# Attention stage: block transposes of X moved from the tensor engine to 16-bit DMA transposes, with the value tiles halved to make room

A Trainium2 kernel in Tile, reviewed for correctness before it was run.

## The reference

~~~python
import numpy as np
import jax
import jax.numpy as jnp
def _softmax(x, axis=-1):
    return jax.nn.softmax(x, axis=axis)
def _gelu(x):
    return jax.nn.gelu(x, approximate=True)
def _silu(x):
    return jax.nn.silu(x)
def _sigmoid(x):
    return jax.nn.sigmoid(x)
def _layernorm(x, axis=-1, eps=1e-05):
    m = jnp.mean(x, axis=axis, keepdims=True)
    v = jnp.var(x, axis=axis, keepdims=True)
    return (x - m) / jnp.sqrt(v + eps)
def _scatter_add(tgt, idx, src, axis=0):
    return tgt.at[idx].add(src)
def _segment_sum(src, seg, n):
    return jax.ops.segment_sum(src, seg, n)
kernel_name = 'mk_decoder_postln_d1_seqx_r4_db32fb'
def setup_inputs(seed: int=0):
    np.random.seed(seed)
    _w = jnp.asarray
    def _rec_inputs():
        import jax
        import jax.numpy as jnp
        _rk = jax.random.key(seed)
        x = -9.806e-05 + 1 * jax.random.normal(jax.random.fold_in(_rk, 1), (8, 256, 256), jnp.float32)
        _lenS = 256 - jax.random.randint(jax.random.fold_in(_rk, 7), (8,), 0, max(1, 256 // 4) + 1, jnp.int32)
        _lenS2 = 120 - jax.random.randint(jax.random.fold_in(_rk, 8), (8,), 0, max(1, 120 // 4) + 1, jnp.int32)
        _ctx_1024P = jax.random.normal(jax.random.fold_in(_rk, 11), (8, 16, 256), jnp.float32)
        _ctx_1024c = jax.random.dirichlet(jax.random.fold_in(_rk, 511), 0.3 * jnp.ones((16,), jnp.float32), (8, 120))
        _ctx_1024t = jnp.einsum('bsk,bkd->bsd', _ctx_1024c, _ctx_1024P)
        _ctx_1024t = _ctx_1024t * jax.lax.rsqrt(jnp.mean(jnp.square(_ctx_1024t)) + 1e-12) * 0.953939
        ctx_1024 = -1.52775e-05 + 0.999936 * (_ctx_1024t + 0.3 * jax.random.normal(jax.random.fold_in(_rk, 611), (8, 120, 256), jnp.float32))
        return (x, ctx_1024)
    x, ctx_1024 = _rec_inputs()
    def _L0_attn_setup():
        import jax, jax.numpy as jnp
        import numpy as np
        DIM = 256
        HEADS = 16
        HEAD_DIM = 64
        key = jax.random.key(seed)
        ks = jax.random.split(key, 6)
        inner = HEADS * HEAD_DIM
        s = 0.02
        return {'x': jax.random.normal(ks[0], (2, 512, DIM), dtype=jnp.float32), 'Wq': jax.random.normal(ks[1], (DIM, inner), dtype=jnp.float32) * s, 'Wk': jax.random.normal(ks[2], (DIM, inner), dtype=jnp.float32) * s, 'Wv': jax.random.normal(ks[3], (DIM, inner), dtype=jnp.float32) * s, 'Wo': jax.random.normal(ks[4], (inner, DIM), dtype=jnp.float32) * s, 'bo': jax.random.normal(ks[5], (DIM,), dtype=jnp.float32) * s}
    _L0_attn_all = _L0_attn_setup()
    _L0_attn_in = {k: v for k, v in _L0_attn_all.items() if k in ('Wq', 'Wk', 'Wv', 'Wo', 'bo')}
    del _L0_attn_all
    def _L0_xattn_setup():
        import jax, jax.numpy as jnp
        import numpy as np
        D = 256
        NUM_ITERS = 3
        EPS = 1e-06
        SCALE = D ** (-0.5)
        def rmsnorm(x, w, eps=EPS):
            return x * jax.lax.rsqrt(jnp.mean(x * x, axis=-1, keepdims=True) + eps) * w
        def gru_cell(x, h, wih, whh, bih, bhh):
            gx = x @ wih.T + bih
            gh = h @ whh.T + bhh
            xr, xz, xn = jnp.split(gx, 3, axis=-1)
            hr, hz, hn = jnp.split(gh, 3, axis=-1)
            r = jax.nn.sigmoid(xr + hr)
            z = jax.nn.sigmoid(xz + hz)
            n = jnp.tanh(xn + r * hn)
            return (1.0 - z) * n + z * h
        key = jax.random.key(seed)
        ks = jax.random.split(key, 8)
        B, K, M, d = (8, 64, 1024, D)
        w_std = d ** (-0.5)
        return {'slots': jax.random.normal(ks[0], (B, K, d), jnp.float32), 'P': jax.random.normal(ks[1], (B, M, d), jnp.float32), 'Wq': jax.random.normal(ks[2], (d, d), jnp.float32) * w_std, 'Wk': jax.random.normal(ks[3], (d, d), jnp.float32) * w_std, 'Wv': jax.random.normal(ks[4], (d, d), jnp.float32) * w_std, 'gru_wih': jax.random.normal(ks[5], (3 * d, d), jnp.float32) * w_std, 'gru_whh': jax.random.normal(ks[6], (3 * d, d), jnp.float32) * w_std, 'gru_bih': jnp.zeros((3 * d,), jnp.float32), 'gru_bhh': jnp.zeros((3 * d,), jnp.float32), 'slot_norm_w': jnp.ones((d,), jnp.float32), 'input_norm_w': jnp.ones((d,), jnp.float32)}
    _L0_xattn_all = _L0_xattn_setup()
    _L0_xattn_in = {k: v for k, v in _L0_xattn_all.items() if k in ('Wq', 'Wk', 'Wv', 'gru_wih', 'gru_whh', 'gru_bih', 'gru_bhh', 'slot_norm_w', 'input_norm_w')}
    del _L0_xattn_all
    def _L0_ffn_setup():
        import jax, jax.numpy as jnp
        import numpy as np
        TOP_K = 2
        def _mlp(x, w1, b1, w2, b2):
            h = jax.nn.gelu(jnp.einsum('bsd,di->bsi', x, w1) + b1)
            return jnp.einsum('bsi,id->bsd', h, w2) + b2
        key = jax.random.key(seed)
        ks = jax.random.split(key, 8)
        B, S, D, I, E = (2, 512, 256, 1024, 8)
        s_in = 1.0 / np.sqrt(D)
        s_mid = 1.0 / np.sqrt(I)
        return {'x': jax.random.normal(ks[0], (B, S, D), jnp.float32), 'gate_w': jax.random.normal(ks[1], (D, E), jnp.float32) * s_in, 'gate_b': jnp.zeros((E,), jnp.float32), 'sh_w1': jax.random.normal(ks[2], (D, I), jnp.float32) * s_in, 'sh_b1': jnp.zeros((I,), jnp.float32), 'sh_w2': jax.random.normal(ks[3], (I, D), jnp.float32) * s_mid, 'sh_b2': jnp.zeros((D,), jnp.float32), 'ew1': jax.random.normal(ks[4], (E, D, I), jnp.float32) * s_in, 'eb1': jnp.zeros((E, I), jnp.float32), 'ew2': jax.random.normal(ks[5], (E, I, D), jnp.float32) * s_mid, 'eb2': jnp.zeros((E, D), jnp.float32)}
    _L0_ffn_all = _L0_ffn_setup()
    _L0_ffn_in = {k: v for k, v in _L0_ffn_all.items() if k in ('gate_w', 'gate_b', 'sh_w1', 'sh_b1', 'sh_w2', 'sh_b2', 'ew1', 'eb1', 'ew2', 'eb2')}
    del _L0_ffn_all
    return {'x': x, 'ctx_1024': ctx_1024, 'L0_attn_Wq': _L0_attn_in['Wq'], 'L0_attn_Wk': _L0_attn_in['Wk'], 'L0_attn_Wv': _L0_attn_in['Wv'], 'L0_attn_Wo': _L0_attn_in['Wo'], 'L0_attn_bo': _L0_attn_in['bo'], 'L0_xattn_Wq': _L0_xattn_in['Wq'], 'L0_xattn_Wk': _L0_xattn_in['Wk'], 'L0_xattn_Wv': _L0_xattn_in['Wv'], 'L0_xattn_gru_wih': _L0_xattn_in['gru_wih'], 'L0_xattn_gru_whh': _L0_xattn_in['gru_whh'], 'L0_xattn_gru_bih': _L0_xattn_in['gru_bih'], 'L0_xattn_gru_bhh': _L0_xattn_in['gru_bhh'], 'L0_xattn_slot_norm_w': _L0_xattn_in['slot_norm_w'], 'L0_xattn_input_norm_w': _L0_xattn_in['input_norm_w'], 'L0_ffn_gate_w': _L0_ffn_in['gate_w'], 'L0_ffn_gate_b': _L0_ffn_in['gate_b'], 'L0_ffn_sh_w1': _L0_ffn_in['sh_w1'], 'L0_ffn_sh_b1': _L0_ffn_in['sh_b1'], 'L0_ffn_sh_w2': _L0_ffn_in['sh_w2'], 'L0_ffn_sh_b2': _L0_ffn_in['sh_b2'], 'L0_ffn_ew1': _L0_ffn_in['ew1'], 'L0_ffn_eb1': _L0_ffn_in['eb1'], 'L0_ffn_ew2': _L0_ffn_in['ew2'], 'L0_ffn_eb2': _L0_ffn_in['eb2']}
def reference(x, ctx_1024, L0_attn_Wq, L0_attn_Wk, L0_attn_Wv, L0_attn_Wo, L0_attn_bo, L0_xattn_Wq, L0_xattn_Wk, L0_xattn_Wv, L0_xattn_gru_wih, L0_xattn_gru_whh, L0_xattn_gru_bih, L0_xattn_gru_bhh, L0_xattn_slot_norm_w, L0_xattn_input_norm_w, L0_ffn_gate_w, L0_ffn_gate_b, L0_ffn_sh_w1, L0_ffn_sh_b1, L0_ffn_sh_w2, L0_ffn_sh_b2, L0_ffn_ew1, L0_ffn_eb1, L0_ffn_ew2, L0_ffn_eb2):
    import jax
    import jax.numpy as jnp
    def _L0_attn_ref(x, Wq, Wk, Wv, Wo, bo):
        import jax, jax.numpy as jnp
        import numpy as np
        DIM = 256
        HEADS = 16
        HEAD_DIM = 64
        N, S, _ = x.shape
        scale = 1.0 / np.sqrt(HEAD_DIM).astype(np.float32)
        q = (x @ Wq).reshape(N, S, HEADS, HEAD_DIM).transpose(0, 2, 1, 3)
        k = (x @ Wk).reshape(N, S, HEADS, HEAD_DIM).transpose(0, 2, 1, 3)
        v = (x @ Wv).reshape(N, S, HEADS, HEAD_DIM).transpose(0, 2, 1, 3)
        logits = jnp.einsum('nhid,nhjd->nhij', q, k) * scale
        causal = 1000000000.0 * (jnp.tril(jnp.ones((S, S), dtype=logits.dtype)) - 1.0)
        logits = logits + causal[None, None, :, :]
        attn = jax.nn.softmax(logits, axis=-1)
        out = jnp.einsum('nhij,nhjd->nhid', attn, v)
        out = out.transpose(0, 2, 1, 3).reshape(N, S, HEADS * HEAD_DIM)
        return out @ Wo + bo
    def _L0_xattn_ref(slots, P, Wq, Wk, Wv, gru_wih, gru_whh, gru_bih, gru_bhh, slot_norm_w, input_norm_w):
        import jax, jax.numpy as jnp
        import numpy as np
        D = 256
        NUM_ITERS = 3
        EPS = 1e-06
        SCALE = D ** (-0.5)
        def rmsnorm(x, w, eps=EPS):
            return x * jax.lax.rsqrt(jnp.mean(x * x, axis=-1, keepdims=True) + eps) * w
        def gru_cell(x, h, wih, whh, bih, bhh):
            gx = x @ wih.T + bih
            gh = h @ whh.T + bhh
            xr, xz, xn = jnp.split(gx, 3, axis=-1)
            hr, hz, hn = jnp.split(gh, 3, axis=-1)
            r = jax.nn.sigmoid(xr + hr)
            z = jax.nn.sigmoid(xz + hz)
            n = jnp.tanh(xn + r * hn)
            return (1.0 - z) * n + z * h
        Pn = rmsnorm(P, input_norm_w)
        k_proj = Pn @ Wk.T
        v_proj = Pn @ Wv.T
        for _ in range(NUM_ITERS):
            sn = rmsnorm(slots, slot_norm_w)
            q_proj = sn @ Wq.T
            scores = jnp.einsum('bkd,bmd->bkm', q_proj, k_proj) * SCALE
            attn = jax.nn.softmax(scores, axis=-2)
            attn = attn / (jnp.sum(attn, axis=-1, keepdims=True) + EPS)
            updates = jnp.einsum('bkm,bmd->bkd', attn, v_proj)
            slots = gru_cell(updates, slots, gru_wih, gru_whh, gru_bih, gru_bhh)
        return slots
    def _L0_ffn_ref(x, gate_w, gate_b, sh_w1, sh_b1, sh_w2, sh_b2, ew1, eb1, ew2, eb2):
        import jax, jax.numpy as jnp
        import numpy as np
        TOP_K = 2
        def _mlp(x, w1, b1, w2, b2):
            h = jax.nn.gelu(jnp.einsum('bsd,di->bsi', x, w1) + b1)
            return jnp.einsum('bsi,id->bsd', h, w2) + b2
        E = ew1.shape[0]
        router_probs = jax.nn.softmax(jnp.einsum('bsd,de->bse', x, gate_w) + gate_b, axis=-1)
        expert_values, expert_indices = jax.lax.top_k(router_probs, k=TOP_K)
        expert_values = expert_values / (jnp.sum(expert_values, axis=-1, keepdims=True) + 1e-09)
        h = jax.nn.gelu(jnp.einsum('bsd,edi->bsei', x, ew1) + eb1)
        all_outputs = jnp.einsum('bsei,eid->bsed', h, ew2) + eb2
        one_hot = jax.nn.one_hot(expert_indices, E, dtype=x.dtype)
        weights_E = (one_hot * expert_values[..., None]).sum(axis=2)
        moe_out = jnp.einsum('bse,bsed->bsd', weights_E, all_outputs)
        return x + _mlp(x, sh_w1, sh_b1, sh_w2, sh_b2) + moe_out
    x = _layernorm(x + _L0_attn_ref(x, L0_attn_Wq, L0_attn_Wk, L0_attn_Wv, L0_attn_Wo, L0_attn_bo), axis=-1)
    x = _layernorm(x + _L0_xattn_ref(x, ctx_1024, L0_xattn_Wq, L0_xattn_Wk, L0_xattn_Wv, L0_xattn_gru_wih, L0_xattn_gru_whh, L0_xattn_gru_bih, L0_xattn_gru_bhh, L0_xattn_slot_norm_w, L0_xattn_input_norm_w), axis=-1)
    x = _layernorm(x + _L0_ffn_ref(x, L0_ffn_gate_w, L0_ffn_gate_b, L0_ffn_sh_w1, L0_ffn_sh_b1, L0_ffn_sh_w2, L0_ffn_sh_b2, L0_ffn_ew1, L0_ffn_eb1, L0_ffn_ew2, L0_ffn_eb2), axis=-1)
    return x
_drawn_inputs = setup_inputs
def setup_inputs(seed=0):
    import zlib
    import numpy as np
    out = dict(_drawn_inputs(seed))
    spreads = {'L0_xattn_gru_bih': (0.0, 0.1),
     'L0_xattn_gru_bhh': (0.0, 0.1),
     'L0_xattn_slot_norm_w': (1.0, 0.2),
     'L0_xattn_input_norm_w': (1.0, 0.2),
     'L0_ffn_gate_b': (0.0, 0.1),
     'L0_ffn_sh_b1': (0.0, 0.1),
     'L0_ffn_sh_b2': (0.0, 0.1),
     'L0_ffn_eb1': (0.0, 0.35),
     'L0_ffn_eb2': (0.0, 0.1)}
    factors = {'L0_attn_Wq': 7.615, 'L0_attn_Wk': 7.924}
    for name, (base, spread) in spreads.items():
        noise = np.random.default_rng([zlib.crc32(name.encode()), seed]).standard_normal(out[name].shape)
        drawn = base * np.exp(spread * noise) if base else spread * noise
        out[name] = jnp.asarray(drawn.astype(out[name].dtype))
    for name, factor in factors.items():
        out[name] = (out[name] * factor).astype(out[name].dtype)
    return out
~~~

## The kernel before

This version passed the check below.

Parts that the change does not touch are left out, as marked.

~~~python
from contextlib import ExitStack
from functools import partial
import concourse.bass as bass
import concourse.tile as tile
from concourse import mybir
from concourse.bass import ds, ts
from concourse.masks import make_identity
from concourse._compat import with_exitstack
F32 = mybir.dt.float32
I32 = mybir.dt.int32
U16 = mybir.dt.uint16
AF = mybir.ActivationFunctionType
ALU = mybir.AluOpType
AX = mybir.AxisListType
B, S, D = 8, 256, 256
NT = B * S
MC = 120
H, HD = 16, 64
NE, FF = 8, 1024
P = 128
DC = D // P
BLK = 512
NBLK = NT // BLK
NSUB = BLK // P
BPB = BLK // S
NPAIR = H // 2
FC = FF // P
ITERS = 3
RT = 256
NSTEP = NT // RT
NPAIRT = 2 * NT // RT
NSINGLE = (2 * NT + NE * (P - 1)) // P - 2 * NPAIRT
NTILE = NPAIRT + NSINGLE
NRARE = 2
NOFTEN = NSINGLE - NRARE
TILES = [t for k in range(NOFTEN) for t in (2 * k, 2 * k + 1, NPAIRT + k)]
TILES += range(2 * NOFTEN, NPAIRT)
RARE = range(NTILE - NRARE, NTILE)
ROWS = NE * NT + RT
SHARED_FIRST = 4
NY = 16
LN_EPS = 1e-5
RMS_EPS = 1e-6
ATT_EPS = 1e-6
TOPK_EPS = 1e-9
NEG = -1e9
LNEXP = "natural_log_exp_and_others"
SIGTANH = "sigmoid_and_others"
# ... lines 49 to 72 left out
):
    nc = tc.nc
    const = ctx.enter_context(tc.tile_pool(name="const", bufs=1))
    act = ctx.enter_context(tc.tile_pool(name="act", bufs=1))
    stat = ctx.enter_context(tc.tile_pool(name="stat", bufs=4))
    pools = {}
    def big(name):
        return pools["big"].tile([P, 2, 512], F32, tag="big", name=name)
    def bank(name):
        return pools["bk"].tile([P, 512], F32, tag="bk", name=name)
# ... lines 83 to 89 left out
    X = [act.tile([P, NSUB, D], F32, tag=f"X{i}", name=f"X{i}") for i in range(NBLK)]
    XT = [act.tile([P, DC, BLK], F32, tag=f"XT{i}", name=f"XT{i}") for i in range(NBLK)]
    def load_x(i):
        nc.sync.dma_start(X[i], x[ts(i, BLK), :].rearrange("(n p) d -> p n d", p=P))
    ident = const.tile([P, P], F32, name="ident")
    make_identity(nc, ident)
    ones = const.tile([P, P], F32, name="ones")
    nc.vector.memset(ones, 1.0)
    eps_ln = const.tile([P, 1], F32, name="eps_ln")
    nc.vector.memset(eps_ln, LN_EPS)
    eps_rms = const.tile([P, 1], F32, name="eps_rms")
    nc.vector.memset(eps_rms, RMS_EPS)
    eps_att = const.tile([P, 1], F32, name="eps_att")
# ... lines 103 to 106 left out
    mask = const.tile([P, 384], F32, name="mask")
    nc.vector.memset(mask, 0.0)
    for c0 in (0, 256):
        nc.gpsimd.affine_select(
            out=mask[:, c0 : c0 + P],
            in_=mask[:, c0 : c0 + P],
# ... lines 113 to 118 left out
    rank = const.tile([P, NE], F32, name="rank")
    nc.gpsimd.iota(
        rank, pattern=[[-1, NE]], base=NE, channel_multiplier=0, allow_small_or_imprecise_dtypes=True
    )
    xd = tc.dram_tile([ROWS, D], F32, name="xd")
    yd = tc.dram_tile([ROWS, D], F32, name="yd")
    for h in range(2):
        nc.sync.dma_start(
            X[0][:, ts(h, NSUB // 2), :], x[ts(h, BLK // 2), :].rearrange("(n p) d -> p n d", p=P)
        )
    vec_sb = const.tile([P, vecs.shape[1]], F32, name="vec_sb")
    bo_sb = const.tile([P, D], F32, name="bo_sb")
    gate_sb = const.tile([P, DC, NE], F32, name="gate_sb")
# ... lines 132 to 137 left out
    xwq_sb = const.tile([P, DC, D], F32, name="xwq_sb")
    xwk_sb = const.tile([P, DC, D], F32, name="xwk_sb")
    xwv_sb = const.tile([P, DC, D], F32, name="xwv_sb")
    wih_sb = const.tile([P, DC, 3 * D], F32, name="wih_sb")
    whh_sb = const.tile([P, DC, 3 * D], F32, name="whh_sb")
    def load_stage2():
        for t, w in ((xwk_sb, xwk), (xwq_sb, xwq), (xwv_sb, xwv), (wih_sb, wihT), (whh_sb, whhT), (gate_sb, gate_w)):
            nc.sync.dma_start(t, w.rearrange("(c p) o -> p c o", p=P))
    cs = ctx.enter_context(tc.tile_pool(name="cs", bufs=1, side="right"))
    c_sb = cs.tile([MC, B, D], F32, name="c_sb")
    cr = cs.tile([MC, B], F32, name="cr")
    def context_normed(j):
        if 0 <= j < B:
            csq = cs.tile([MC, D], F32, tag="csq", name=f"csq_{j}")
# ... lines 152 to 155 left out
        if 0 <= b < B:
            nc.gpsimd.tensor_tensor(
                c_sb[:, b, :], c_sb[:, b, :], cr[:, b : b + 1].to_broadcast([MC, D]), ALU.mult
            )
    def load_shared():
        w1_sb = sh.tile([P, DC, FF], F32, name="sh1")
        w2_sb = sh.tile([P, FC, D], F32, name="sh2")
        nc.sync.dma_start(w1_sb, sh_w1.rearrange("(c p) f -> p c f", p=P))
        nc.sync.dma_start(w2_sb, sh_w2.rearrange("(c p) d -> p c d", p=P))
        return w1_sb, w2_sb
    def to_feature_major(i):
        for dc in range(DC):
            pt = bank(f"xt_{i}_{dc}")
            for n in range(NSUB):
                nc.tensor.transpose(pt[:, ts(n, P)], X[i][:, n, ts(dc, P)], ident)
            evac(XT[i][:, dc, :], pt)
    def moments(x, mv=None, parts=None):
        if mv is None:
            mv = stat.tile([P, NSUB, 2], F32, tag="mv", name="mv")
        for n in range(x.shape[1]) if parts is None else parts:
            st = stat.tile([P, 6], F32, tag="bnst", name="bnst")
# ... lines 177 to 179 left out
    def root(x, mv):
        k = x.shape[1]
        rstd = stat.tile([P, NSUB], F32, tag="rstd", name="rstd")[:, 0:k]
        power(rstd, mv[:, 0:k, 1], -0.5, bias=eps_ln)
        return rstd
    def refine(x, mv, rstd):
        k = x.shape[1]
        step = stat.tile([P, NSUB], F32, tag="step", name="step")[:, 0:k]
# ... lines 188 to 199 left out
    MV = {}
# ... lines 201 to 203 left out
    with (
        tc.tile_pool(name="a1", bufs=1) as a1,
        tc.tile_pool(name="a2", bufs=2) as a2,
        tc.tile_pool(name="a4", bufs=4) as a4,
        tc.manual_schedule(engines={mybir.EngineType.DVE, mybir.EngineType.Pool}),
    ):
        psum1 = ExitStack()
        ps_s = psum1.enter_context(tc.tile_pool(name="ps_s", bufs=3, space=bass.MemoryType.PSUM))
        ps_o = psum1.enter_context(tc.tile_pool(name="ps_o", bufs=2, space=bass.MemoryType.PSUM))
        ps_m = psum1.enter_context(tc.tile_pool(name="ps_m", bufs=3, space=bass.MemoryType.PSUM))
        pools["bk"] = ps_m
        wq_sb = a1.tile([P, DC, H * HD], F32, name="wq_sb")
        wk_sb = a1.tile([P, DC, H * HD], F32, name="wk_sb")
        wv_sb = a1.tile([P, DC, H * HD], F32, name="wv_sb")
        wo_sb = a1.tile([P, NPAIR, D], F32, name="wo_sb")
        for cols in (slice(0, 2 * P), slice(2 * P, H * HD)):
            for t, w in ((wq_sb, wq), (wk_sb, wk)):
                nc.scalar.dma_start(t[:, :, cols], w[:, cols].rearrange("(c p) o -> p c o", p=P))
        nc.sync.dma_start(wv_sb, wv.rearrange("(c p) o -> p c o", p=P))
        nc.scalar.preload_act_table_set(LNEXP)
        nc.sync.dma_start(bo_sb, rows[0:1, 0:D].to_broadcast([P, D]))
        for i in range(1, NBLK):
            load_x(i)
        nc.sync.dma_start(wo_sb, wo.rearrange("(c p) o -> p c o", p=P))
        nc.sync.dma_start(vec_sb, vecs)
        load_stage2()
        nc.sync.dma_start(c_sb, cx.rearrange("b m d -> m b d"))
        qk = {}
        V = [None] * NBLK
        OT = [None] * NBLK
        steps = [(i, pr, bi) for i in range(NBLK) for pr in range(NPAIR) for bi in range(BPB)]
        live = {}
        def project(g, which):
            i, pr = divmod(g, NPAIR)
            w = (wq_sb, wk_sb)[which]
            pq = bank(f"pq_{g}_{which}")
            for dc in range(DC):
                nc.tensor.matmul(pq, w[:, dc, ts(pr, P)], XT[i][:, dc, :], start=dc == 0, stop=dc == DC - 1)
            t = a4.tile([P, BLK], F32, tag=f"qk{which}", name=f"qk_{g}_{which}")
            nc.vector.tensor_copy(t, pq)
            qk[g, which] = t
        def values(i, n, hf):
            if V[i] is None:
                V[i] = a2.tile([P, NSUB, H * HD], F32, tag="v", name=f"v_{i}")
            pv = bank(f"pv_{i}_{n}_{hf}")
            for dc in range(DC):
                nc.tensor.matmul(
                    pv, XT[i][:, dc, ts(n, P)], wv_sb[:, dc, ts(hf, 512)], start=dc == 0, stop=dc == DC - 1
                )
            nc.vector.tensor_copy(V[i][:, n, ts(hf, 512)], pv)
        def scores(k):
            i, pr, bi = steps[k]
            g = i * NPAIR + pr
            qT, kT = qk[g, 0], qk[g, 1]
            t0 = bi * S
            pp = [ps_s.tile([P, 512], F32, tag="pp", name=f"pp_{k}_{h}") for h in range(2)]
            rows2 = [slice(h * HD, (h + 1) * HD) for h in range(2)]
            for h, r in enumerate(rows2):
                nc.tensor.matmul(pp[h][:, 0:P], qT[r, ds(t0, P)], kT[r, ds(t0, P)], start=True, stop=True)
            for h, r in enumerate(rows2):
                nc.tensor.matmul(pp[h][:, P:384], qT[r, ds(t0 + P, P)], kT[r, ds(t0, S)], start=True, stop=True)
            live[k] = pp
        seg = (slice(0, P), slice(P, 384))
        def least(k):
            pp = live.pop(k)
            sc = a4.tile([P, 2, 384], F32, tag="sc", name=f"sc_{k}")
            nmax = stat.tile([P, 2, 2], F32, tag="nmax", name="nmax")
            for h in range(2):
                for t in range(2):
                    nc.vector.tensor_tensor_reduce(
                        out=sc[:, h, seg[t]],
                        in0=pp[h][:, seg[t]],
                        in1=mask[:, seg[t]],
                        scale=-(HD**-0.5),
                        scalar=3.0e38,
                        op0=ALU.add,
# ... lines 280 to 282 left out
            sums = stat.tile([P, 2, 2], F32, tag="sums", name="sums")
# ... lines 284 to 294 left out
        def weigh(k):
            sc, sums = live[k]
            nc.vector.reciprocal(sums, sums)
            for t in range(2):
                w = seg[t].stop - seg[t].start
                nc.gpsimd.tensor_tensor(
                    sc[:, :, seg[t]],
                    sc[:, :, seg[t]],
# ... lines 303 to 305 left out
        def split(k):
            sc, sums = live.pop(k)
            n = 2 * 384
            planes = a2.tile([P, 2, n], U16, tag="planes", name=f"planes_{k}")
            words = sc.rearrange("p h c -> p (h c)").bitcast(U16).rearrange("p (n w) -> p w n", w=2)
            if steps[k][0] + 1 < NBLK:
                nc.scalar.copy(planes, words)
            else:
                nc.gpsimd.tensor_copy(planes[:, :, ts(1, n // 2)], words[:, :, ts(1, n // 2)])
                nc.scalar.copy(planes[:, :, ts(0, n // 2)], words[:, :, ts(0, n // 2)])
            turned = a2.tile([P, 2 * n // P, P], U16, tag="turned", name=f"turned_{k}")
            nc.sync.dma_start_transpose(turned, planes.rearrange("p w n -> p (w n)"))
            live[k] = turned
        def joined(k):
            turned = live.pop(k)
            pT = a2.tile([P, 2, 384], F32, tag="pT", name=f"pT_{k}")
            nc.vector.tensor_copy(
                pT.rearrange("p h c -> p (h c)").bitcast(U16).rearrange("p (n w) -> p w n", w=2),
                turned.rearrange("p (w c) q -> p w (c q)", w=2),
            )
            live[k] = pT
        def attend_values(k):
            i, pr, bi = steps[k]
            pT = live.pop(k)
            if OT[i] is None:
                OT[i] = a2.tile([P, NPAIR, BLK], F32, tag="ot", name=f"ot_{i}")
            po = ps_o.tile([P, 512], F32, tag="po", name=f"po_{k}")[:, 0:S]
            for c, q0 in ((0, 0), (1, P)):
                for h in range(2):
                    nc.tensor.matmul(
                        po[ts(h, HD), q0:S],
                        V[i][:, 2 * bi + c, ts(2 * pr + h, HD)],
                        pT[:, h, 0:S] if c == 0 else pT[:, h, S:384],
                        start=c == 0,
                        stop=c == 1,
                    )
            nc.scalar.copy(OT[i][:, pr, ts(bi, S)], po)
        def add_bo(i):
            nc.gpsimd.tensor_tensor(X[i], X[i], bo_sb.unsqueeze(1).to_broadcast([P, NSUB, D]), ALU.add)
        def outputs(i, n):
            py = bank(f"py_{i}_{n}")[:, 0:D]
            for pr in range(NPAIR):
                nc.tensor.matmul(py, OT[i][:, pr, ts(n, P)], wo_sb[:, pr, :], start=pr == 0, stop=pr == NPAIR - 1)
            nc.vector.tensor_tensor(X[i][:, n, :], py, X[i][:, n, :], ALU.add)
            MV[i] = moments(X[i], MV.get(i), (n,))
        def between(i, j):
            nxt, prev = i + 1 < NBLK, i > 0
            if nxt and j == 0:
                to_feature_major(i + 1)
                add_bo(i + 1)
            if nxt and j in V_AT:
                values(i + 1, *divmod(V_AT.index(j), 2))
            if prev and nxt:
                if j in O_AT:
                    outputs(i - 1, O_AT.index(j))
                if j == O_AT[-1]:
                    RS[i - 1] = root(X[i - 1], MV[i - 1])
                half = j - O_AT[-1] - 1
                if half == 0:
                    refine(X[i - 1], MV[i - 1], RS[i - 1])
                if half in (0, 1):
                    scaled(X[i - 1], MV[i - 1], RS[i - 1], range(2 * half, 2 * half + 2))
                if j == 2 * NPAIR - 1:
                    to_feature_major(i - 1)
            if i in (1, 2):
                context_normed(2 * NPAIR * (i - 1) + j - 3)
        V_AT = (2, 3, 4, 6, 7, 8, 10, 11)
        O_AT = (1, 5, 9, 12)
        RS = {}
        ahead = 3
        idle = ps_s.tile([P, 512], F32, tag="pp", name="idle")
        def keep_running(n):
            for _ in range(n):
                nc.tensor.matmul(idle[:, 0:P], ones, ones, start=True, stop=True)
        pt0 = [bank(f"xt_0_{dc}") for dc in range(DC)]
        keep_running(8)
        for n in range(NSUB):
            for dc in range(DC):
                nc.tensor.transpose(pt0[dc][:, ts(n, P)], X[0][:, n, ts(dc, P)], ident)
            if n % 2:
                keep_running(1)
        for dc in range(DC):
            evac(XT[0][:, dc, :], pt0[dc])
        keep_running(1)
        add_bo(0)
        for which in range(2):
            project(0, which)
        values(0, 0, 0)
        scores(0)
        least(0)
        values(0, 0, 1)
        scores(1)
        least(1)
# ... lines 399 to 403 left out
        split(1)
        values(0, 1, 0)
        scores(2)
        least(2)
        for m in range(3, 2 * NSUB):
            values(0, *divmod(m, 2))
        for which in range(2):
            project(2, which)
        last = len(steps)
        for k in range(last + 1):
            i, j = divmod(k, 2 * NPAIR)
            if k + ahead - 1 < last:
                weigh(k + ahead - 1)
# ... lines 417 to 419 left out
            if k:
                if k > last - NSUB:
                    outputs(NBLK - 2, k - 1 - last + NSUB)
                attend_values(k - 1)
            if k + ahead - 1 < last:
                split(k + ahead - 1)
            if k < last:
                joined(k)
                if k + 6 < 2 * NBLK * NPAIR:
                    project(*divmod(k + 6, 2))
                between(i, j)
        normalize(X[NBLK - 2], MV[NBLK - 2])
        for n in range(NSUB):
            outputs(NBLK - 1, n)
        normalize(X[NBLK - 1], MV[NBLK - 1])
        psum1.close()
        pools["big"] = ctx.enter_context(tc.tile_pool(name="ps_big", bufs=2, space=bass.MemoryType.PSUM))
        pools["bk"] = ctx.enter_context(tc.tile_pool(name="ps_bk", bufs=4, space=bass.MemoryType.PSUM))
    sh = ctx.enter_context(tc.tile_pool(name="sh", bufs=1, side="right"))
    fr = ctx.enter_context(tc.tile_pool(name="fr", bufs=1, side="right"))
    fr2 = ctx.enter_context(tc.tile_pool(name="fr2", bufs=2, side="right"))
    stage2 = ExitStack()
    bp = stage2.enter_context(tc.tile_pool(name="bp", bufs=1))
    b1 = stage2.enter_context(tc.tile_pool(name="b1", bufs=1))
    b2p = stage2.enter_context(tc.tile_pool(name="b2", bufs=2))
    shared = load_shared()
    zeros = b1.tile([P, D], F32, name="zeros")
    nc.gpsimd.memset(zeros, 0.0)
    for table in (xd, yd):
        nc.sync.dma_start(
            table.rearrange("(p r) d -> p r d", p=P), zeros.unsqueeze(1).to_broadcast([P, ROWS // P, D])
        )
    fh = ctx.enter_context(tc.tile_pool(name="fh", bufs=2, side="right"))
    nsub_all = NBLK * NSUB
    hot1 = fr.tile([P, nsub_all, NE], F32, name="hot1")
    hot2 = fr.tile([P, nsub_all, NE], F32, name="hot2")
    wt1 = fr.tile([P, nsub_all], F32, name="wt1")
    wt2 = fr.tile([P, nsub_all], F32, name="wt2")
    slots = [fr.tile([P, nsub_all], I32, name=f"slot{j}") for j in range(2)]
    cur = fr.tile([P, nsub_all, NE], F32, name="cur")
    before = fr.tile([P, nsub_all + 1, NE], F32, name="before")
    nc.gpsimd.memset(before[:, 0, :], 0.0)
    upper = fr.tile([P, P], F32, name="upper")
    nc.gpsimd.memset(upper, 1.0)
    nc.gpsimd.affine_select(
        out=upper,
        in_=upper,
# ... lines 467 to 472 left out
    def iota(name, pattern):
# ... lines 474 to 476 left out
        t = fr.tile([P, n], F32, name=name)
        nc.gpsimd.iota(t, pattern=pattern, base=0, channel_multiplier=0, allow_small_or_imprecise_dtypes=True)
        return t
    first_row = iota("first_row", [[NT, NE + 1]])
    steps_rt = iota("steps_rt", [[RT, NSTEP]])
    experts = iota("experts", [[1, NE + 1]])
    pair_no = fr.tile([P, NTILE], F32, name="pair_no")
    pair_row = fr.tile([P, NTILE], F32, name="pair_row")
    left_no = fr.tile([P, NTILE], F32, name="left_no")
    def count(t, n, pattern, base=0):
        nc.gpsimd.iota(
            t[:, n], pattern=pattern, base=base, channel_multiplier=0, allow_small_or_imprecise_dtypes=True
        )
# ... lines 490 to 495 left out
    count(pair_row, one, [[P, NSINGLE]], NPAIRT * RT)
    nc.gpsimd.memset(left_no[:, two], float(NT))
    for j in range(NE - NOFTEN):
        nc.gpsimd.memset(left_no[:, NPAIRT - 1 - j : NPAIRT - j], float(NOFTEN + j))
    count(left_no, one, [[1, NSINGLE]])
    gate_b = fr.tile([P, NE], F32, name="gate_b")
    nc.sync.dma_start(gate_b, rows[0:1, D : D + NE].to_broadcast([P, NE]))
    shared_b = fr.tile([P, D], F32, name="shared_b")
    nc.sync.dma_start(shared_b, b2[NE : NE + 1, :].to_broadcast([P, D]))
    def tt(o, a, b, op):
        nc.vector.tensor_tensor(o, a, b, op)
    pnT = b1.tile([P, DC, B, MC], F32, name="pnT")
    M = b1.tile([P, DC, B, MC], F32, name="M")
    G = b1.tile([MC, B, 3 * D], F32, name="G")
    brz = b1.tile([P, 4], F32, name="brz")
    nc.vector.tensor_tensor(brz, bih[:, 0:4], bhh[:, 0:4], ALU.add)
    AT = bp.tile([P, DC, D], F32, name="AT")
    C = bp.tile([P, DC, 3 * D], F32, name="C")
    def context_transposed():
        for dc in range(DC):
            for hf in range(2):
                pt = bank(f"pn_{dc}_{hf}")
                for k in range(4):
                    nc.tensor.transpose(pt[:, ds(k * MC, MC)], c_sb[:, 4 * hf + k, ts(dc, P)], ident[:MC, :MC])
                nc.vector.tensor_scalar(
                    pnT[:, dc, ts(hf, 4), :].rearrange("p b m -> p (b m)"),
                    pt[:, 0 : 4 * MC],
                    w_inp[:, dc : dc + 1],
                    None,
                    ALU.mult,
                )
# ... lines 527 to 532 left out
    def inputs_joined():
        for d in range(DC):
            pc = big(f"pc_{d}")
            for hf in range(2):
                for o in range(DC):
                    nc.tensor.matmul(
                        pc[:, hf, 0:384],
                        xwv_sb[:, o, ts(d, P)],
                        wih_sb[:, o, ts(hf, 384)],
                        start=o == 0,
                        stop=o == DC - 1,
                    )
            evac(C[:, d, :].rearrange("p (a b) -> p a b", a=2), pc[:, :, 0:384])
    def keys():
        for hf in range(2):
            for d in range(DC):
                pm = bank(f"pm_{d}_{hf}")
                for o in range(DC):
                    nc.tensor.matmul(
                        pm[:, 0 : 4 * MC],
                        AT[:, o, ts(d, P)],
                        pnT[:, o, ts(hf, 4), :].rearrange("p b m -> p (b m)"),
                        start=o == 0,
                        stop=o == DC - 1,
                    )
                nc.vector.tensor_scalar(
                    M[:, d, ts(hf, 4), :].rearrange("p b m -> p (b m)"),
                    pm[:, 0 : 4 * MC],
                    w_slot[:, d : d + 1],
# ... lines 562 to 565 left out
    def given(b):
        pg = big(f"pg_{b}")
        for hf in range(2):
            for o in range(DC):
                nc.tensor.matmul(
                    pg[:MC, hf, 0:384], pnT[:, o, b, :], C[:, o, ts(hf, 384)], start=o == 0, stop=o == DC - 1
                )
        evac(G[:, b, :].rearrange("p (a c) -> p a c", a=2), pg[:MC, :, 0:384])
    phases = [(it, i) for it in range(ITERS) for i in range(NBLK)]
    RR, AT_ = {}, {}
    def norms(p):
# ... lines 577 to 579 left out
        sq = b2p.tile([P, DC, BLK], F32, tag="sq", name=f"sq_{p}")
        nc.gpsimd.tensor_tensor(sq, XT[i], XT[i], ALU.mult)
        nc.gpsimd.tensor_tensor(sq[:, 0, :], sq[:, 0, :], sq[:, 1, :], ALU.add)
        pr = bank(f"pr_{p}")
        nc.tensor.matmul(pr[:MC, :], ones[:, :MC], sq[:, 0, :], start=True, stop=True)
        rr = b2p.tile([MC, BLK], F32, tag="rr", name=f"rr_{p}")
        power(rr, pr[:MC, :], -0.5, bias=eps_rms[:MC], scale=1.0 / D)
        RR[p] = rr
    def softmax(p):
# ... lines 589 to 591 left out
        pz = bank(f"pz_{p}")
        for bi in range(BPB):
            for dc in range(DC):
                nc.tensor.matmul(
                    pz[:MC, ts(bi, S)],
                    M[:, dc, BPB * i + bi, :],
                    XT[i][:, dc, ts(bi, S)],
                    start=dc == 0,
                    stop=dc == DC - 1,
                )
        at = b2p.tile([MC, BPB, S], F32, tag="at", name=f"at_{p}", bufs=4)
        tt(at.rearrange("p a b -> p (a b)"), pz[:MC, :], RR.pop(p), ALU.mult)
        nm = stat.tile([MC, BPB], F32, tag="nm", name="nm")
        sm = stat.tile([MC, BPB], F32, tag="sm", name="sm")
        nc.vector.tensor_reduce(nm, at, AX.X, ALU.max, negate=True)
        for bi in range(BPB):
            nc.scalar.activation(
                at[:, bi, :], at[:, bi, :], AF.Exp, bias=nm[:, bi : bi + 1], accum_out=sm[:, bi : bi + 1]
            )
        nc.vector.reciprocal(sm, sm)
        nc.gpsimd.tensor_tensor(at, at, sm.unsqueeze(2).to_broadcast([MC, BPB, S]), ALU.mult)
        AT_[p] = at
    def shares(p):
# ... lines 615 to 619 left out
        den = b2p.tile([MC, BLK], F32, tag="den", name=f"den_{p}")
        power(den, pd[:MC, :], -1.0, bias=eps_att[:MC])
        tt(atf, atf, den, ALU.mult)
    def gate(p, g, hidden, given):
        it, i = phases[p]
        pg = big(f"gate_{p}_{g}")
        for oc in range(DC):
            o = ts(DC * g + oc, P)
            if hidden:
                for dc in range(DC):
                    nc.tensor.matmul(
                        pg[:, oc, :],
                        whh_sb[:, dc, o],
                        XT[i][:, dc, :],
                        start=dc == 0,
                        stop=not given and dc == DC - 1,
                    )
            if given:
                for bi in range(BPB):
                    nc.tensor.matmul(
                        pg[:, oc, ts(bi, S)],
                        G[:, BPB * i + bi, o],
                        AT_[p][:, bi, :],
                        start=not hidden,
                        stop=not hidden or bi == BPB - 1,
                    )
        return pg
    def phase(p, between):
        it, i = phases[p]
        sT = XT[i]
        def tmp(tag):
            return b2p.tile([P, DC, BLK], F32, tag=tag, name=f"{tag}_{p}")
# ... lines 652 to 676 left out
    def residual(i):
        for n2 in range(NSUB // 2):
            pt = bank(f"st_{i}_{n2}").rearrange("p (a b) -> p a b", b=D)
            for a in range(2):
                for dc in range(DC):
                    nc.tensor.transpose(pt[:, a, ts(dc, P)], XT[i][:, dc, ts(2 * n2 + a, P)], ident)
            tt(X[i][:, ts(n2, 2), :], pt, X[i][:, ts(n2, 2), :], ALU.add)
        MV[i] = moments(X[i])
# ... lines 685 to 690 left out
    def route_turn(i):
        to_feature_major(i)
    def route_rest(i):
        shape = [P, NSUB, NE]
        def t(name):
            return fr2.tile(shape, F32, tag=name, name=f"{name}_{i}")
        def s(name):
            return fr2.tile([P, NSUB], F32, tag=name, name=f"{name}_{i}")
# ... lines 699 to 701 left out
        for n in range(NSUB):
            for dc in range(DC):
                nc.tensor.matmul(
                    pl[:, n, :], XT[i][:, dc, ts(n, P)], gate_sb[:, dc, :], start=dc == 0, stop=dc == DC - 1
                )
        pb, mx, sm = t("pb"), s("mx"), s("sm")
# ... lines 708 to 729 left out
        tt(den, top1, top2, ALU.add)
        nc.vector.tensor_scalar(den, den, TOPK_EPS, None, ALU.add)
        nc.vector.reciprocal(den, den)
        tt(wt1[:, blk], top1, den, ALU.mult)
# ... lines 734 to 738 left out
    def place(i):
# ... lines 740 to 745 left out
        row = fr2.tile(shape, F32, tag="row", name=f"row_{i}")
# ... lines 747 to 752 left out
        for j, hot in enumerate((hot1, hot2)):
            tt(hot[:, blk, :], hot[:, blk, :], row, ALU.mult)
            at_row = fr2.tile([P, NSUB], F32, tag=f"at_row{j}", name=f"at_row{j}_{i}")
            nc.vector.tensor_reduce(at_row, hot[:, blk, :], AX.X, ALU.add)
            nc.vector.tensor_copy(slots[j][:, blk], at_row)
        for n in range(NSUB):
            for slot in slots:
                g = i * NSUB + n
                put = nc.gpsimd.indirect_dma_start(
                    out=xd[:, :],
                    out_offset=bass.IndirectOffsetOnAxis(ap=slot[:, g : g + 1], axis=0),
                    in_=X[i][:, n, :],
                    in_offset=None,
                )
                if puts:
# ... lines 768 to 770 left out
    def tables():
        pt = bank("total")[:, 0:NE]
        nc.tensor.matmul(pt, ones, before[:, nsub_all, :], start=True, stop=True)
        total = fr.tile([P, NE], F32, name="total")
        nc.vector.tensor_copy(total, pt)
        none = float(NE * NT)
        def steps_below(name, x):
            more = fr.tile([P, NE, NSTEP], F32, name=f"more_{name}")
            shape = [P, NE, NSTEP]
            tt(more, x.unsqueeze(2).to_broadcast(shape), steps_rt.unsqueeze(1).to_broadcast(shape), ALU.is_gt)
            num = fr.tile([P, NE], F32, name=f"num_{name}")
            nc.vector.tensor_reduce(num, more, AX.X, ALU.add)
            return num
        def ends(name, num):
            end = [fr.tile([P, NE], F32, name=f"end_{name}{k}") for k in range(2)]
# ... lines 786 to 792 left out
        def owners(name, end, no):
            shape = [P, NTILE, NE]
            past = fr.tile(shape, F32, name=f"past_{name}")
            tt(past, end.unsqueeze(1).to_broadcast(shape), no.unsqueeze(2).to_broadcast(shape), ALU.is_le)
            te = fr.tile([P, NTILE], F32, name=f"te_{name}")
            nc.vector.tensor_reduce(te, past, AX.X, ALU.add)
            return te
        def looked_up(name, te, origin):
            shape = [P, NTILE, NE + 1]
            mine = fr.tile(shape, F32, name=f"mine_{name}")
            tt(mine, te.unsqueeze(2).to_broadcast(shape), experts.unsqueeze(1).to_broadcast(shape), ALU.is_equal)
            tt(mine, mine, origin.unsqueeze(1).to_broadcast(shape), ALU.mult)
            tr = fr.tile([P, NTILE], F32, name=f"tr_{name}")
            nc.vector.tensor_reduce(tr, mine, AX.X, ALU.add)
            return tr
        anyof = steps_below("any", total)
        nc.vector.tensor_scalar(total, total, -float(P), None, ALU.add)
        pairs = steps_below("pairs", total)
        left = fr.tile([P, NE], F32, name="left")
        tt(left, anyof, pairs, ALU.subtract)
        pair_end, left_end = ends("pairs", pairs), ends("left", left)
        pair_origin = fr.tile([P, NE + 1], F32, name="pair_origin")
        left_origin = fr.tile([P, NE + 1], F32, name="left_origin")
# ... lines 816 to 826 left out
        tt(tr, tr, pair_row, ALU.add)
        nc.vector.tensor_scalar(tr, tr, none, None, ALU.min)
        over = fr.tile([P, 1], F32, name="over")
        nc.vector.tensor_scalar(over, pair_end[:, NE - 1 : NE], -float(NPAIRT), 0.0, ALU.add, ALU.max)
        nc.vector.tensor_scalar(over, over, -2.0, None, ALU.mult)
        tt(left_no[:, one], left_no[:, one], over.to_broadcast([P, NSINGLE]), ALU.add)
        spare = fr.tile([P, 1], F32, name="spare")
        nc.vector.tensor_scalar(spare, pair_end[:, NE - 1 : NE], -1.0, float(NPAIRT), ALU.mult, ALU.add)
        nc.vector.tensor_scalar(spare, spare, 0.0, None, ALU.max)
        rare = slice(RARE.start, NTILE)
        tt(left_no[:, rare], left_no[:, rare], spare.to_broadcast([P, NRARE]), ALU.add)
        te2 = owners("left", left_end, left_no)
        tr2 = looked_up("left", te2, left_origin)
        free = fr.tile([P, NTILE], F32, name="free")
        nc.vector.tensor_scalar(free, te, float(NE), None, ALU.is_ge)
        for a, b, n in ((te, te2, float(NE)), (tr, tr2, none)):
            nc.vector.scalar_tensor_tensor(b, b, -n, free, ALU.add, ALU.mult)
            tt(a, a, b, ALU.add)
        tei = fr.tile([P, NTILE + 1], I32, name="tei")
        nc.vector.tensor_copy(tei[:, NTILE : NTILE + 1], te[:, RARE.start : RARE.start + 1])
        nc.vector.tensor_scalar(te, te, float(NE - 1), None, ALU.min)
        nc.vector.tensor_copy(tei[:, 0:NTILE], te)
        tri = fr.tile([P, NTILE], I32, name="tri")
# ... lines 850 to 865 left out
    for b in range(B):
        given(b)
        if b in (1, 3):
            to_feature_major(NBLK - 2 + b // 2)
    shares(0)
    last = len(phases) - NBLK
    for p in range(len(phases)):
        work = [[(shares, p + 1)], [(norms, p + 2), (softmax, p + 2)], [], []]
# ... lines 874 to 882 left out
    f2 = ctx.enter_context(tc.tile_pool(name="f2", bufs=2))
    f1 = ctx.enter_context(tc.tile_pool(name="f1", bufs=1))
    wff = ctx.enter_context(tc.tile_pool(name="wff", bufs=2))
    def up(w1_sb, bias, rhs, name):
        hT = fh.tile([P, FC, RT], F32, tag="hT", name=f"hT_{name}")
# ... lines 888 to 914 left out
    Z = [f1.tile([P, NSUB, D], F32, name=f"Z{i}") for i in range(NBLK)]
    HT = {}
    def shared_up(u):
        i, h = divmod(u, BLK // RT)
        HT["s", u] = up(shared[0], b1c[:, NE, :], XT[i][:, :, ts(h, RT)], f"s{u}")
    def shared_bias(u):
        i, h = divmod(u, BLK // RT)
        nc.vector.scalar_tensor_tensor(
            Z[i][:, ts(h, RT // P), :],
# ... lines 924 to 929 left out
    def shared_down(u):
        i, h = divmod(u, BLK // RT)
        if u < SHARED_FIRST:
            shared_bias(u)
        hT = HT.pop(("s", u))
        po = bank(f"pf_s{u}").rearrange("p (a b) -> p a b", b=D)
        down_group(po[:, 0, :], shared[1], hT, 0)
# ... lines 937 to 941 left out
    TI = {}
# ... lines 943 to 946 left out
    def tile_fetch(t):
        row = nc.sync.value_load(tri[0:1, t : t + 1], min_val=0, max_val=ROWS - RT)
        xg = f2.tile([P, 2, D], F32, tag="xg", name=f"xg_{t}", bufs=4)[:, 0 : groups(t), :]
        load = nc.sync.dma_start(xg, rows_of(xd, row, t))
        for put in puts:
            tc.add_manual_dep(
# ... lines 953 to 958 left out
    def tile_weights(t):
        e = nc.sync.value_load(tei[0:1, t : t + 1], min_val=0, max_val=NE - 1)
        w1_sb = wff.tile([P, DC, FF], F32, tag="w1", name=f"w1_{t}")
        w2_sb = wff.tile([P, FC, D], F32, tag="w2", name=f"w2_{t}")
        bt = f2.tile([P, FC], F32, tag="bt", name=f"bt_{t}", bufs=3)
        b2t = f2.tile([P, D], F32, tag="b2t", name=f"b2t_{t}", bufs=3)
        nc.sync.dma_start(w1_sb, ew1[ds(e, 1), :, :].rearrange("e (c p) f -> p (e c) f", p=P))
        nc.sync.dma_start(bt, vecs[:, ds(e * FC, FC)])
        TI[t] += [w1_sb, w2_sb, bt, b2t, e]
    def tile_weights2(t):
        row, xgT, w1_sb, w2_sb, bt, b2t, e = TI[t]
        nc.sync.dma_start(w2_sb, ew2[ds(e, 1), :, :].rearrange("e (c p) d -> p (e c) d", p=P))
        nc.sync.dma_start(b2t, b2[ds(e, 1), :].to_broadcast([P, D]))
    def tile_turn(t):
        xg = TI[t][1]
# ... lines 974 to 978 left out
        xgT = f2.tile([P, DC, RT], F32, tag="xgT", name=f"xgT_{t}")[:, :, 0 : n * P]
# ... lines 980 to 984 left out
    def tile_down(t):
        row, xgT, w1_sb, w2_sb, bt, b2t, e = TI.pop(t)
        n = groups(t)
        po = down(w2_sb, HT.pop(("t", t)), f"t{t}", groups=n)
        yo = f2.tile([P, 2, D], F32, tag="yo", name=f"yo_{t}")[:, 0:n, :]
        tt(yo, po[:, 0:n, :], b2t.unsqueeze(1).to_broadcast([P, n, D]), ALU.add)
        nc.sync.dma_start(rows_of(yd, row, t), yo)
    Y = {}
    def fetch_back(i):
        for n in range(NSUB):
            for j, slot in enumerate(slots):
                g = i * NSUB + n
                y = f2.tile([P, D], F32, tag="y", name=f"y_{g}_{j}", bufs=NY)
                nc.gpsimd.indirect_dma_start(
                    out=y,
                    out_offset=None,
                    in_=yd[:, :],
                    in_offset=bass.IndirectOffsetOnAxis(ap=slot[:, g : g + 1], axis=0),
                )
                Y[g, j] = y
    def take_back(i):
        for n in range(NSUB):
            g = i * NSUB + n
            for j, wt in enumerate((wt1, wt2)):
                z = Z[i][:, n, :]
                nc.vector.scalar_tensor_tensor(z, Y.pop((g, j)), wt[:, g : g + 1], z, ALU.mult, ALU.add)
    def finish(i, n0, n1):
        layernorm(Z[i][:, n0:n1, :])
        nc.sync.dma_start(out[ts(i, BLK), :].rearrange("(n p) d -> p n d", p=P)[:, n0:n1, :], Z[i][:, n0:n1, :])
    nunit = NT // RT
    shared_up(0)
# ... lines 1016 to 1105 left out
def kernel(**inputs):
# ... lines 1107 to 1153 left out
    for name, v in args_np:
        v = _np.ascontiguousarray(v)
        arrays[f"in_{name}_dram"] = v
        args.append(
            nc.dram_tensor(f"in_{name}_dram", v.shape, _mybir.dt.from_np(v.dtype), kind="ExternalInput").ap()
        )
    args.append(nc.dram_tensor("out_0_dram", (NT, D), F32, kind="ExternalOutput").ap())
# ... lines 1161 to 1165 left out
~~~

## The change

The change takes most of the X to XT transposes of the attention stage off the tensor engine. `turn` has GpSimd split a block of X into low and high 16-bit planes and starts one DMA transpose. `turned` later joins the planes into XT with one vector copy, so the transfer runs behind other steps. The SBUF for the two staging tiles comes from storing V as half-head tiles in three slots instead of whole tiles in two, with `V_AT` reordered so that each half is filled just after an older half is finished with.

~~~diff
--- before.py
+++ after.py
@@ -228,9 +228,9 @@
         nc.sync.dma_start(vec_sb, vecs)
         load_stage2()
         nc.sync.dma_start(c_sb, cx.rearrange("b m d -> m b d"))
         qk = {}
-        V = [None] * NBLK
+        V = {}
         OT = [None] * NBLK
         steps = [(i, pr, bi) for i in range(NBLK) for pr in range(NPAIR) for bi in range(BPB)]
         live = {}
         def project(g, which):
@@ -242,16 +242,16 @@
             t = a4.tile([P, BLK], F32, tag=f"qk{which}", name=f"qk_{g}_{which}")
             nc.vector.tensor_copy(t, pq)
             qk[g, which] = t
         def values(i, n, hf):
-            if V[i] is None:
-                V[i] = a2.tile([P, NSUB, H * HD], F32, tag="v", name=f"v_{i}")
+            if (i, hf) not in V:
+                V[i, hf] = a2.tile([P, NSUB, H * HD // 2], F32, tag="v", name=f"v_{i}_{hf}", bufs=3)
             pv = bank(f"pv_{i}_{n}_{hf}")
             for dc in range(DC):
                 nc.tensor.matmul(
                     pv, XT[i][:, dc, ts(n, P)], wv_sb[:, dc, ts(hf, 512)], start=dc == 0, stop=dc == DC - 1
                 )
-            nc.vector.tensor_copy(V[i][:, n, ts(hf, 512)], pv)
+            nc.vector.tensor_copy(V[i, hf][:, n, :], pv)
         def scores(k):
             i, pr, bi = steps[k]
             g = i * NPAIR + pr
             qT, kT = qk[g, 0], qk[g, 1]
@@ -329,13 +329,14 @@
             pT = live.pop(k)
             if OT[i] is None:
                 OT[i] = a2.tile([P, NPAIR, BLK], F32, tag="ot", name=f"ot_{i}")
             po = ps_o.tile([P, 512], F32, tag="po", name=f"po_{k}")[:, 0:S]
+            hf = pr // (NPAIR // 2)
             for c, q0 in ((0, 0), (1, P)):
                 for h in range(2):
                     nc.tensor.matmul(
                         po[ts(h, HD), q0:S],
-                        V[i][:, 2 * bi + c, ts(2 * pr + h, HD)],
+                        V[i, hf][:, 2 * bi + c, ts(2 * (pr % (NPAIR // 2)) + h, HD)],
                         pT[:, h, 0:S] if c == 0 else pT[:, h, S:384],
                         start=c == 0,
                         stop=c == 1,
                     )
@@ -347,15 +348,34 @@
             for pr in range(NPAIR):
                 nc.tensor.matmul(py, OT[i][:, pr, ts(n, P)], wo_sb[:, pr, :], start=pr == 0, stop=pr == NPAIR - 1)
             nc.vector.tensor_tensor(X[i][:, n, :], py, X[i][:, n, :], ALU.add)
             MV[i] = moments(X[i], MV.get(i), (n,))
+        turning = {}
+        def turn(i):
+            planes = a2.tile([P, 2, DC, NSUB, P], U16, tag="xp", name=f"xp_{i}", bufs=1)
+            for dc in range(DC):
+                words = X[i][:, :, ts(dc, P)].bitcast(U16).rearrange("p n (f w) -> p w n f", w=2)
+                nc.gpsimd.tensor_copy(planes[:, :, dc, :, :], words)
+            t = a2.tile([P, 2 * DC * NSUB, P], U16, tag="xt", name=f"xt_{i}", bufs=1)
+            nc.sync.dma_start_transpose(t, planes.rearrange("p w c n f -> p (w c n f)"))
+            turning[i] = t
+        def turned(i):
+            nc.vector.tensor_copy(
+                XT[i].rearrange("p c t -> p (c t)").bitcast(U16).rearrange("p (n w) -> p w n", w=2),
+                turning.pop(i).rearrange("p (w c) q -> p w (c q)", w=2),
+            )
         def between(i, j):
             nxt, prev = i + 1 < NBLK, i > 0
             if nxt and j == 0:
-                to_feature_major(i + 1)
+                turn(i + 1)
                 add_bo(i + 1)
+            if nxt and j == 2:
+                turned(i + 1)
             if nxt and j in V_AT:
-                values(i + 1, *divmod(V_AT.index(j), 2))
+                hf, n = divmod(V_AT.index(j), NSUB)
+                values(i + 1, n, hf)
+            if i > 1 and j == 2:
+                turned(i - 2)
             if prev and nxt:
                 if j in O_AT:
                     outputs(i - 1, O_AT.index(j))
                 if j == O_AT[-1]:
@@ -365,12 +385,12 @@
                     refine(X[i - 1], MV[i - 1], RS[i - 1])
                 if half in (0, 1):
                     scaled(X[i - 1], MV[i - 1], RS[i - 1], range(2 * half, 2 * half + 2))
                 if j == 2 * NPAIR - 1:
-                    to_feature_major(i - 1)
+                    turn(i - 1)
             if i in (1, 2):
                 context_normed(2 * NPAIR * (i - 1) + j - 3)
-        V_AT = (2, 3, 4, 6, 7, 8, 10, 11)
+        V_AT = (3, 4, 6, 7, 10, 11, 13, 14)
         O_AT = (1, 5, 9, 12)
         RS = {}
         ahead = 3
         idle = ps_s.tile([P, 512], F32, tag="pp", name="idle")
~~~

## The check

The check is the build for the chip, then a run in the instruction-level simulator with its race detector on. The run must end, and the outputs must be finite and agree with the reference within bounds. The ways it can end:

A. it passes
B. a data race: two accesses to the same memory (SBUF, PSUM or DRAM) that nothing orders, a PSUM bank conflict among them
C. a semaphore race: a wait that different increments can meet, or an increment or clear that is not ordered with a wait and can change what the wait sees
D. deadlock or hang: instructions wait on each other for ever, whether the build finds the cycle, the simulator stops, or the run times out
E. NaN or inf turns up in an output or on the way
F. wrong values: finite, but they differ from the reference by more than the check allows
G. a read of memory that was never written or still holds another tile's data, or an access out of bounds
H. the build refuses the kernel: no space, an operand or instruction that the hardware rules do not allow, or a check of the builder such as low-precision accumulation
I. the chip stops the program with an error

## The review, before the run

**Space.** The old `v` tag took 2 × 16 KiB per partition. The new one takes 3 × 8 KiB. `xp` and `xt` hold 2·2·4·128 u16 each, 4 KiB apiece with `bufs=1`. The total stays at 32 KiB.

**Layout of the transpose.** `planes[p,w,c,n,f]` holds word w of `X[p,n,c*128+f]`. The DMA gives `t[f,(w c n),p]`, following the working pattern of `split`. `turned` writes word w of `XT[f,c,n*128+q]` from it. That is the arrangement `to_feature_major` made. The bitcast is on a sliced AP whose last dim is contiguous, which should be accepted. The names `turned` inside `split` and `joined` are locals, so the new function does not clash with them.

**V slots.** `V[0,0]` is last read by `attend_values(7)` in trip 8, and `V[1,1]` is first written at trip 10. `V[0,1]` is last read in trip 16, and `V[2,0]` is first written at trip 19. `V[1,0]` is last read in trip 24, and `V[2,1]` is first written at trip 26. The head index `2 * (pr % (NPAIR // 2)) + h` matches the half. Three slots suffice.

**XT readiness.** `turned(i + 1)` is at j=2. The first `values` is at j=3, and the first `project` of the next block is at j=10.

**X hazards.** `turn(i + 1)` reads X on GpSimd before `add_bo(i + 1)` writes it on the same engine, and Tile tracks the pair. `turn(i - 1)` at j=15 follows both `scaled` halves at j=13 and 14.

**Transpose streams.** The Trainium skill's "DMA: Bandwidth & Descriptors" warns that transposes in flight on two streams corrupt each other. Here every transpose is issued from `nc.sync`, so there is one stream.

**The single `xt` slot.** This deserves the least trust. The calls in order of trips are:
- k=0: `turn(1)`; k=2: `turned(1)`.
- k=16: `turn(2)`; k=18: `turned(2)`.
- k=31 (i=1, j=15): `turn(0)` through `turn(i - 1)`.
- k=32 (i=2, j=0): `turn(3)` through `turn(i + 1)`.
- k=34 (i=2, j=2): `turned(3)`, and after it `turned(0)`.
- k=47: `turn(1)`; k=50: `turned(1)`.

From k=32 to k=34 two blocks are between `turn` and `turned`, but `t` is allocated with `tag="xt"` and `bufs=1`. `xt_0` is written first and holds the slot. It is released only after its one reader, the vector copy in `turned(0)`. The DMA that writes `xt_3` must wait for that release.

In `between`, `if nxt and j == 2: turned(i + 1)` comes before `if i > 1 and j == 2: turned(i - 2)`. So the copy out of `xt_3` precedes the copy out of `xt_0`.

With free scheduling the vector engine could take the ready `turned(0)` first. However, the block is under `tc.manual_schedule(engines={mybir.EngineType.DVE, mybir.EngineType.Pool})`, which keeps vector work in written order.

The cycle is therefore: the copy of `turned(3)` waits for the DMA into `xt_3`. That DMA waits for the release of `xt_0`. The release waits for the copy of `turned(0)`, which stands behind the copy of `turned(3)` on the vector engine. Nothing breaks it, and the slot allocator should report it at build.

The single `xp` slot is not part of the cycle. `xp_0` is released when the transpose into `xt_0` ends, and that transpose waits for nothing later.

Calling `turned(i - 2)` before `turned(i + 1)`, or giving `xt` two slots, would remove the cycle. Two slots would cost 4 KiB more.

**Numerics.** The 16-bit planes carry the fp32 bits unchanged, and u16-to-u16 copies are already used for the probabilities.

Chances: A 5%, B 1%, C 1%, D 86%, E 0.5%, F 2%, G 1%, H 3%, I 0.5%.

Forecast: D

## The result

The version deadlocked.

~~~text
DeadlockException: Deadlock detected!
Tile xt_3_1706 (needed by I-1707, InstDmaTransposeAnt from kernel.py::359) is waiting for a slot of tag 'xt' of pool 'a2' (bufs=1); all of that tag's slots are held by xt_0_1663.
If the tiles on a line above must be live at the same time, raise bufs= for their tag or give some of them another tag.
  line 1181, in kernel: with _tile.TileContext(nc) as tc:
~~~

## The repair

A later version passed the same check. Against the failing version:

~~~diff
--- before.py
+++ after.py
@@ -359,39 +359,39 @@
             nc.sync.dma_start_transpose(t, planes.rearrange("p w c n f -> p (w c n f)"))
             turning[i] = t
         def turned(i):
             nc.vector.tensor_copy(
                 XT[i].rearrange("p c t -> p (c t)").bitcast(U16).rearrange("p (n w) -> p w n", w=2),
                 turning.pop(i).rearrange("p (w c) q -> p w (c q)", w=2),
             )
         def between(i, j):
             nxt, prev = i + 1 < NBLK, i > 0
+            if i > 1 and j == 0:
+                turned(i - 2)
             if nxt and j == 0:
                 turn(i + 1)
                 add_bo(i + 1)
             if nxt and j == 2:
                 turned(i + 1)
             if nxt and j in V_AT:
                 hf, n = divmod(V_AT.index(j), NSUB)
                 values(i + 1, n, hf)
-            if i > 1 and j == 2:
-                turned(i - 2)
             if prev and nxt:
                 if j in O_AT:
                     outputs(i - 1, O_AT.index(j))
                 if j == O_AT[-1]:
                     RS[i - 1] = root(X[i - 1], MV[i - 1])
                 half = j - O_AT[-1] - 1
                 if half == 0:
                     refine(X[i - 1], MV[i - 1], RS[i - 1])
                 if half in (0, 1):
                     scaled(X[i - 1], MV[i - 1], RS[i - 1], range(2 * half, 2 * half + 2))
-                if j == 2 * NPAIR - 1:
+                if half == 1:
                     turn(i - 1)
             if i in (1, 2):
                 context_normed(2 * NPAIR * (i - 1) + j - 3)
         V_AT = (3, 4, 6, 7, 10, 11, 13, 14)
         O_AT = (1, 5, 9, 12)
         RS = {}
         ahead = 3
         idle = ps_s.tile([P, 512], F32, tag="pp", name="idle")
         def keep_running(n):
~~~

## Which parts matter

Each of these was run through the same check:

- only the part of the repair at lines 376 to 377 (from `if i > 1 and j == 2:`) of the failing version: gave wrong values ("output 0 (8, 256, 256): relative error 4.778e-02 (under 2e-2 is asked for); farthest at (1, 87, 157): -0.2822478711605072 for 0.5928894877433777")
- only the part of the repair at lines 388 to 388 (from `if j == 2 * NPAIR - 1:`) of the failing version: deadlocked, as before
- the repair without its part at lines 368 to 368 (from `if nxt and j == 0:`) of the failing version: gave wrong values ("output 0 (8, 256, 256): relative error 4.778e-02 (under 2e-2 is asked for); farthest at (1, 87, 157): -0.2822478711605072 for 0.5928894877433777")
- the repair without its part at lines 388 to 388 (from `if j == 2 * NPAIR - 1:`) of the failing version: passed the check

## Why

Blocks pass through `turn` and `turned` in `between(i, j)`. There are four blocks and 16 trips per block, so trip `k` has `i, j = divmod(k, 16)`. The staging tile is `t = a2.tile(..., tag="xt", name=f"xt_{i}", bufs=1)`, so only one may be live at a time.

In the failing version, the relevant code order is:
- k=31 (i=1, j=15): `turn(i - 1)` issues the transpose into `xt_0`.
- k=32 (i=2, j=0): `turn(i + 1)` issues the transpose into `xt_3`.
- k=34 (i=2, j=2): `turned(i + 1)` copies out of `xt_3`.
- k=34, later in the same call: `turned(i - 2)` copies out of `xt_0`.

The first write to `xt_0` precedes the first write to `xt_3`, so `xt_0` takes the only slot. It is freed once its last access, the copy in `turned(0)`, is done. The transpose into `xt_3` therefore waits for that copy.

The copy stands behind the copy of `xt_3` on the vector engine. The code runs under `tc.manual_schedule(engines={mybir.EngineType.DVE, mybir.EngineType.Pool})`, so vector work stays as written. The copy of `xt_3` in turn waits for the transpose into `xt_3`, which closes the cycle. The message names both ends: `xt_3` needed by an `InstDmaTransposeAnt`, and the slot "held by xt_0_1663".

The repair makes three edits:
- **`turned(i - 2)` added at `j == 0`, before `turn(i + 1)`.** The copy of `xt_0` now comes at k=32, ahead of the transpose into `xt_3`. In code order at most one `xt` tile is live.
- **`turned(i - 2)` deleted at `j == 2`.** This is the other half of the move.
- **`turn(i - 1)` moved from `j == 2 * NPAIR - 1` to `half == 1`.** It now comes at j=14 instead of j=15.

The runs separate these. The deletion alone gave wrong values, and so did the repair without the addition, with the same error of 4.778e-02. With no reader left, the slot frees after the transfer and the deadlock is gone, but XT[0] and XT[1] go into the next stage without being refilled with normalised X. The farthest element is in batch 1, which belongs to block 0. That only silences the deadlock.

The third edit alone still deadlocked, and the repair without it passed, so it has nothing to do with the fault. It gives the transfer one more trip before the copy, which is now earlier; any gain in time is not run. The first two edits together are the cure: both copies are kept and the lifetimes no longer overlap.

The halved V tiles, the new `V_AT` and the attention indexing are the same in the failing and the passing version.

Two things stay unsettled. The message shows only the slot, so the vector-order half of the cycle rests on the `manual_schedule` line and on the cure by reordering. Two other remedies are not run: swapping the two calls at `j == 2`, or giving `xt` two slots.

## On a chip

The build refuses this version, so no program reaches a chip. If the same waits were emitted by hand they could never be met and the kernel would hang, which fits the Trainium skill's "Debugging Trainium Hangs", where an unsatisfiable set of dependencies is a usual cause. No chip run is shown.

## The review in hindsight

The review forecast D and named the same tag, holder and waiter as the tool. The deciding step was to list every `turn` and `turned` call by trip. That showed blocks 0 and 3 both staged between k=32 and k=34 with `bufs=1`. It then asked which copy comes first in `between` and whether the vector engine could swap them. Counting slots alone would not have been enough, because the version that passed also has one slot; it copies the older tile out before the next fill.

The review said that calling `turned(i - 2)` before `turned(i + 1)`, or giving `xt` two slots, "would remove the cycle". The version that passed does the first, and moves the copy ahead of `turn(i + 1)` as well; two slots were not run. The V section also lists only three of the slot reuses and leaves out those for block 3. Those fit as well: `V[3,0]` is first written at k=35 after the last read of `V[1,1]` at k=32, and `V[3,1]` at k=42 after `V[2,0]` at k=40.

## What to carry to other kernels

When a one-slot tile is filled in one call and emptied in another, list the fills and drains over all trips in code order, across block boundaries and not only within one block. If a second fill comes before the first drain, check whether the first drain is written behind the second on an engine that is held in written order. A deadlock that vanishes when a drain is deleted is not thereby repaired: here that run built and gave wrong values, while moving the drain ahead of the next fill passed.
